# A change to a kernel

A Trainium2 kernel in raw Bass. Each change is traced through the code before it is run; then its result is given, and at the end why.

## The inputs

The reference program's inputs, by name, type and shape:

~~~text
x: float32 [8, 128, 512]
itok_B_9_3973: int32 [8]
condB_codebook: float32 [8]
L0_cond_conv_w: float32 [1, 1, 5]
L0_ffn_w_gate: float32 [1376, 512]
L0_ffn_w_up: float32 [1376, 512]
L0_ffn_w_down: float32 [512, 1376]
L1_cond_weight: float32 [512, 512]
L1_cond_scale_log: float32 [512, 4, 1]
L1_cond_lora_A: float32 [64, 512]
L1_cond_lora_B: float32 [512, 64]
L1_ffn_W_base: float32 [512, 512]
L1_ffn_b_base: float32 [512]
L1_ffn_lora_A: float32 [16, 8, 512]
L1_ffn_lora_B: float32 [16, 512, 8]
L1_ffn_router_W: float32 [16, 512]
L1_ffn_router_b: float32 [16]
L1_ffn_domain_prior: float32 [16]
L1_ffn_active: int32 [4]
~~~

## The kernel

This version passes the check below. Parts that the changes do not touch are left out, as marked.

~~~python
from contextlib import ExitStack
import concourse.bass as bass
from concourse import mybir
F32 = mybir.dt.float32
F32R = mybir.dt.float32r
BF16 = mybir.dt.bfloat16
I16 = mybir.dt.int16
I32 = mybir.dt.int32
ALU = mybir.AluOpType
ACT = mybir.ActivationFunctionType
AX = mybir.AxisListType
P = 128
NB, E, H = 8, 128, 512
F = 1376
KH = H // P
KF = -(-F // P)
FL = F - (KF - 1) * P
CHUNKS = [(0, 464), (464, 464), (928, 448)]
NC = len(CHUNKS)
NCB = 8
NT = NCB - 1
GROUP = 128
RANK0 = 64
LORA0_FACTOR = 32.0 / RANK0
NE, NACT, RK = 16, 4, 8
ZC = NACT * RK
ZL = ZC + NACT
ZS = 3 * ZC + 2
TAPS = 5
SMALL = NCB + TAPS + NB + NACT
NW = float(F * H)
QMAX = 127.0
EPS = 1e-5
ROUND = 1.5 * 2 ** 23
WARM_UP = 3
ROW_BLOCKS = (0, 2, 1, 3)
DOWN_PARTS = [(0, 3, P), (3, 3, P), (6, 2, P), (8, 2, P), (KF - 1, 1, FL)]
DOWN_BY_ACT = (0, 2, 3, 4)
def build(nc, x, small, w_gate_t, w_up_t, w_down_t, cond_w, scale_log, lora0, w_base_t, b_base,
          lora1, router, out):
    with ExitStack() as ctx:
        def sb(name, shape, dt=F32):
            return ctx.enter_context(nc.sbuf_tensor(name, shape, dt))
        def sem(name):
            return ctx.enter_context(nc.semaphore(name))
        bank = [ctx.enter_context(nc.psum_tensor(f"bank{i}", [P, 512], F32)) for i in range(8)]
        bank_hT = [bank[0][:].bitcast(BF16), bank[1][:].bitcast(BF16)]
        bank_down = bank[2]
        bank_xT = bank[3][:].bitcast(BF16)
        bank_zt = [bank[3], bank[1]]
        bank_zr = bank[3]
        bank_zs = [bank[3], bank[1]]
        bank_m = [bank[7], bank[6], bank[0], bank[1]]
        bank_ms = bank[2]
        bank_delta = bank[0:4]
        bank_cb = bank[4:8]
        bank_sel = bank[0]
        bank_b = bank[1]
        bank_conv = bank[2][:, 0:NB]
        bank_total = [bank[3][:, 0:KH], bank[5][:, 0:KH], bank[1][:, 0:len(DOWN_PARTS)]]
        bank_warm = bank[4]
        bank_g = [bank[4], bank[6]]
        bank_u = [bank[5], bank[7]]
        bank_y = [bank[i] for i in (4, 5, 6, 7, 2, 0, 4, 5)]
        xs = sb("xs", [P, NB, H])
        raw = [sb("raw_gate_down", [P, KF * H]), sb("raw_up", [P, KH * F])]
        raw_gate = raw[0][:, 0:KH * F].rearrange("p (k f) -> p k f", k=KH)
        raw_up = raw[1][:, :].rearrange("p (k f) -> p k f", k=KH)
        raw_down = raw[0][:, :].rearrange("p (j h) -> p j h", j=KF)
        cond = sb("cond", [P, KH, H])
        wbt = sb("wbt", [P, KH, H])
        lora_sb = sb("lora_sb", [P, 2, H])
        lora_a, lora_bt = lora_sb[0:RANK0, 0, :], lora_sb[0:RANK0, 1, :]
        slog = sb("slog", [P, KH, KH])
        small_sb = sb("small_sb", [P, SMALL])
        cb = small_sb[:, 0:NCB]
        cw = small_sb[:, NCB:NCB + TAPS]
        len_i = small_sb[:, NCB + TAPS:NCB + TAPS + NB].bitcast(I32)
        act_i = small_sb[:, NCB + TAPS + NB:SMALL].bitcast(I32)
        l1ab = sb("l1ab", [NE * RK, 2, H])
        l1a, l1b = l1ab[:, 0, :], l1ab[:, 1, :]
        rwp = sb("rwp", [NE, H + 2])
        rw, pr = rwp[:, 0:H], rwp[:, H:H + 2]
        bb = sb("bb", [1, H])
        t_iota = sb("t_iota", [P, H])
        diff = sb("diff", [P, P])
        pick = sb("pick", [P, NACT, RK])
        part = sb("part", [P, 1])
        ident = sb("ident", [P, P])
        ident_b = sb("ident_b", [P, P], BF16)
        fold_two = sb("fold_two", [P, ZL])
        fold_tmp = sb("fold_tmp", [P, ZL])
        ones = sb("ones", [P, P])
        bias_rows = sb("bias_rows", [1, ZS])
        low_row = sb("low_row", [P, 1])
        sign_row = sb("sign_row", [P, 1])
        tmp_row = sb("tmp_row", [P, 1])
        two_row = sb("two_row", [P, 1])
        cbm = sb("cbm", [P, 4])
        cbn = sb("cbn", [P, NCB])
        th = sb("th", [P, NT])
        step = sb("step", [P, NT])
        step_h = sb("step_h", [P, NT], F32R)
        step_l = sb("step_l", [P, NT])
        diag_h = sb("diag_h", [P, NB, P], F32R)
        diag_l = sb("diag_l", [P, NT, P], F32R)
        scl = sb("scl", [P, KH, KH])
        scl_inv = sb("scl_inv", [P, KH, KH])
        delta = sb("delta", [P, KH, H])
        fr = sb("fr", [P, 4, KH * H], F32R)
        mask = [fr[:, i, :].rearrange("p (k h) -> p k h", k=KH) for i in range(4)]
        x1t_h = fr[:, 0:2, :].rearrange("p a (b k e) -> p (a b) k e", b=4, k=KH)
        x1t_l = fr[:, 2:4, :].rearrange("p a (b k e) -> p (a b) k e", b=4, k=KH)
        table_use = sb("table_use", [P, 1])
        junk = sb("junk", [P, H])
        act_f = sb("act_f", [P, NACT])
        act_n = sb("act_n", [P, NACT])
        act8 = sb("act8", [P, NACT])
        sel_er = sb("sel_er", [P, ZS])
        sel_e = sb("sel_e", [NE, NACT])
# ... lines 121 to 124 left out
        b_high = fr[0:ZS, 3, 3 * H:4 * H]
        b_stack = sb("b_stack", [ZS, H], F32R)
        len_f = sb("len_f", [P, NB])
        len_r = sb("len_r", [P, NB])
# ... lines 129 to 138 left out
        s_u = sb("s_u", [P, NB])
        wsum = sb("wsum", [P, 3, len(DOWN_PARTS)])
        wtot = sb("wtot", [P, 3])
        wscale = sb("wscale", [P, 3])
# ... lines 143 to 182 left out
        zz_h = diag_l[:].rearrange("p t c -> p (t c)")[:, 0:NB * ZC].rearrange("p (b c) -> p b c", b=NB)
        zt = diag_h[0:ZS, :, :]
        ld_small, ld_lora, ld_slog, ld_exp = sem("ld_small"), sem("ld_lora"), sem("ld_slog"), sem("ld_exp")
        ld_cond = [sem(f"ld_cond{k}") for k in range(KH)]
# ... lines 187 to 189 left out
        ld_up = [sem(f"ld_up{k}") for k in range(KH)]
        ld_down = [sem(f"ld_down{i}") for i in range(len(DOWN_PARTS))]
        stored = sem("stored")
        iota_done = sem("iota_done")
        ident_done = sem("ident_done")
# ... lines 195 to 209 left out
        b_done = sem("b_done")
# ... lines 211 to 239 left out
        msh_done = sem("msh_done")
        msl_done = sem("msl_done")
        m_out = sem("m_out")
        mh_done = sem("mh_done")
        ml_done = sem("ml_done")
        xq_done = sem("xq_done")
        xt_ps = sem("xt_ps")
        xt_done = sem("xt_done")
        gu_ps = sem("gu_ps")
        silu_done = sem("silu_done")
        hmul_done = sem("hmul_done")
        hscale_done = sem("hscale_done")
        hint_done = sem("hint_done")
        hb_done = sem("hb_done")
        ht_ps = sem("ht_ps")
        ht_done = sem("ht_done")
        down_ps = sem("down_ps")
        x1_done = sem("x1_done")
        x1t_ps = sem("x1t_ps")
        x1h_done = sem("x1h_done")
        x1l_done = sem("x1l_done")
        zlt_ps = sem("zlt_ps")
        zlt_done = sem("zlt_done")
        zl_ps = sem("zl_ps")
        lmax_done = sem("lmax_done")
        ex_done = sem("ex_done")
        zs_done = sem("zs_done")
        zt_ps = sem("zt_ps")
        zt_done = sem("zt_done")
        y_ps = sem("y_ps")
        res_done = sem("res_done")
        dve_chain = sem("dve_chain")
        def chunk_no(b, c):
            return NC * b + c
        block = ctx.enter_context(nc.Block())
        @block.sync
        def _(sp):
            cond_v = cond_w.rearrange("(k p) h -> p k h", p=P)
            for k in range(KH):
                sp.dma_start(cond[:, k, :], cond_v[:, k, :]).then_inc(ld_cond[k], 16)
            sp.dma_start(l1ab[:], lora1).then_inc(ld_exp, 16)
            sp.dma_start(rwp[:], router).then_inc(ld_exp, 16)
            sp.dma_start(bb[:], b_base).then_inc(ld_exp, 16)
            sp.dma_start(wbt[:], w_base_t.rearrange("(k p) c -> p k c", p=P)).then_inc(ld_wbase, 16)
            for b in range(NB):
                sp.dma_start(xs[:, b, :], x[b]).then_inc(ld_x[b], 16)
            gate_v = w_gate_t.rearrange("(k p) f -> p k f", p=P)
            up_v = w_up_t.rearrange("(k p) f -> p k f", p=P)
            for k in range(KH):
                sp.dma_start(raw_gate[:, k, :], gate_v[:, k, :]).then_inc(ld_gate[k], 16)
            for k in range(KH):
                sp.dma_start(raw_up[:, k, :], up_v[:, k, :]).then_inc(ld_up[k], 16)
            sp.wait_ge(tern_out, NC)
            for i, (j0, n, rows) in enumerate(DOWN_PARTS):
                src = w_down_t[j0 * P:j0 * P + (n - 1) * P + rows, :].rearrange("(j p) h -> p j h", p=rows)
                sp.dma_start(raw_down[0:rows, j0:j0 + n, :], src).then_inc(ld_down[i], 16)
            for b in range(NB):
                sp.wait_ge(res_done, b + 1)
                sp.dma_start(out[b], xs[:, b, :]).then_inc(stored, 16)
            sp.wait_ge(stored, 16 * NB)
        @block.gpsimd
        def _(pool):
            pool.iota(diff[:], [[-1, P]], 0, 1, allow_small_or_imprecise_dtypes=True).then_inc(iota_done, 1)
            pool.iota(pick[:], [[0, NACT], [-1, RK]], 0, 1, allow_small_or_imprecise_dtypes=True).then_inc(iota_done, 1)
            pool.iota(part[:], [[0, 1]], 0, 1, allow_small_or_imprecise_dtypes=True).then_inc(iota_done, 1)
            pool.memset(sel_er[:], 0.0).then_inc(iota_done, 1)
            pool.iota(t_iota[:], [[1, H]], 0, 0, allow_small_or_imprecise_dtypes=True).then_inc(iota_done, 1)
            pool.memset(ones[:], 1.0).then_inc(iota_done, 1)
            pool.memset(bias_rows[:], 1.0).then_inc(iota_done, 1)
            pool.wait_ge(iota_done, 7)
            pool.memset(bias_rows[:, 0:3 * ZC], 0.0).then_inc(iota_done, 2)
            pool.tensor_scalar(low_row[:], part[:], float(2 * ZC), None, ALU.is_ge).then_inc(rows_done, 1)
            pool.tensor_scalar(tmp_row[:], part[:], float(3 * ZC), None, ALU.is_equal).then_inc(rows_done, 1)
            pool.wait_ge(rows_done, 2)
            pool.tensor_tensor(low_row[:], low_row[:], tmp_row[:], ALU.subtract).then_inc(rows_done, 1)
            pool.wait_ge(rows_done, 3)
            pool.tensor_scalar(sign_row[:], low_row[:], -2.0, 1.0, ALU.mult, ALU.add).then_inc(rows_done, 1)
            pool.tensor_scalar(two_row[:], part[:], float(3 * ZC), 1.0, ALU.is_lt, ALU.add).then_inc(rows_done, 1)
            pool.tensor_scalar(fold_two[:], diff[:, 0:ZL], 0.0, None, ALU.is_equal).then_inc(rows_done, 1)
            pool.tensor_scalar(fold_tmp[:], diff[:, 0:ZL], float(ZL), None, ALU.is_equal).then_inc(rows_done, 1)
            pool.wait_ge(rows_done, 7)
            pool.tensor_tensor(fold_two[:], fold_two[:], fold_tmp[:], ALU.add).then_inc(rows_done, 1)
            for k in range(0, KH, 2):
                pool.wait_ge(norm_step, k + 1)
                v = cond[:, k, :].rearrange("p (g i) -> p g i", g=KH)
                pool.tensor_tensor(v, v, scl_inv[:, k, :].unsqueeze(2).broadcast_to([P, KH, GROUP]),
                                   ALU.mult).then_inc(norm_done, 1)
            pool.wait_ge(ld_small, 16)
            pool.tensor_scalar(band[:], diff[:], -2.0, cw[:, 0:1], ALU.is_equal, ALU.mult).then_inc(band_step, 1)
            for i in range(1, TAPS):
                pool.tensor_scalar(band_t[:], diff[:], float(i - 2), cw[:, i:i + 1], ALU.is_equal,
                                   ALU.mult).then_inc(band_step, 1)
                pool.wait_ge(band_step, 2 * i)
                pool.tensor_tensor(band[:], band[:], band_t[:], ALU.add)\
                    .then_inc(band_step if i < TAPS - 1 else band_done, 1)
                if i < TAPS - 1:
                    pool.wait_ge(band_step, 2 * i + 1)
            pool.wait_ge(ch_done, 1)
            pool.tensor_tensor(m_l[:], wbt[:], m_h[:].bitcast(F32), ALU.subtract)\
                .then_inc(cl_done, 1)
            pool.wait_ge(delta_done, KH)
            for k in range(0, KH, 2):
                pool.wait_ge(value_done, k + 1)
                pool.tensor_tensor(cond[:, k, :], cond[:, k, :], delta[:, k, :], ALU.add).then_inc(weff_even, 1)
            for k in range(0, KH, 2):
                pool.wait_ge(wh_done, ROW_BLOCKS.index(k) + 1)
                pool.tensor_tensor(w_l[:, k, :], cond[:, k, :], w_h[:, k, :].bitcast(F32),
                                   ALU.subtract).then_inc(wl_even, 1)
            pool.wait_ge(xq_done, 1)
            for b in range(1, NB):
                pool.wait_ge(qx_done, 1 + b // 2)
                if b >= 2:
                    pool.wait_ge(xq_done, b)
                pool.tensor_scalar(junk[:], xs[:, b, :], gate[:, b:b + 1], qx[:, b:b + 1],
                                   ALU.mult, ALU.mult).then_inc(xf_done, 1)
                pool.wait_ge(xf_done, b)
                if b >= 2:
                    pool.wait_ge(xt_ps, b - 1)
                pool.tensor_scalar(xq_b[:, b % 2, :], junk[:], ROUND, ROUND, ALU.add,
                                   ALU.subtract).then_inc(xq_done, 1)
            for k in range(KH):
# ... lines 361 to 364 left out
        def _(act):
# ... lines 366 to 372 left out
            def diagonals(i):
                act.activation(diag_h[:, i, :], ident[:], ACT.Copy,
                               scale=step_h[:, i:i + 1].bitcast(F32)).then_inc(diag_done, 1)
                act.activation(diag_l[:, i, :], ident[:], ACT.Copy, scale=step_l[:, i:i + 1]).then_inc(diag_done, 1)
# ... lines 377 to 389 left out
            def weight_sum(i, k, src, rows=P):
                n = src.shape[1] * (src.shape[2] if len(src.shape) > 2 else 1)
                dst = junk_a[0:rows, 0:n]
                if k > 0:
                    act.wait_ge(wsum_done[i], k)
                elif i > 0:
                    act.wait_ge(wsum_done[i - 1], KH)
                if len(src.shape) > 2:
                    dst = dst.rearrange("p (j h) -> p j h", j=src.shape[1])
                act.activation(dst, src, ACT.Abs, accum_out=wsum[0:rows, i, k:k + 1]).then_inc(wsum_done[i], 1)
# ... lines 400 to 403 left out
            def weight_sum_up(k):
                act.wait_ge(ld_up[k], 16)
                weight_sum(1, k, raw_up[:, k, :])
            def rounded_chunk(i, c):
                n = i * NC + c
                f0, w = CHUNKS[c]
                act.wait_ge(winv_done, i + 1)
                if n >= 2:
                    act.wait_ge(tern_out, n - 1)
                src = (raw_gate, raw_up)[i]
                act.activation(tern_i[:, n % 2, 0:KH * w].rearrange("p (k f) -> p k f", k=KH),
                               src[:, :, f0:f0 + w], ACT.Copy, scale=winv[:, i:i + 1]).then_inc(tern_int, 1)
            weight_sum_up(0)
            for n, k in enumerate(ROW_BLOCKS):
                act.wait_ge(*((weff_even, k // 2 + 1) if k % 2 == 0 else (weff_odd, k // 2 + 1)))
                act.activation(w_h[:, k, :], cond[:, k, :], ACT.Copy).then_inc(wh_done, 1)
# ... lines 420 to 433 left out
            def x_evacuate(b):
                act.wait_ge(xt_ps, b + 1)
                if b >= 2:
                    act.wait_ge(gu_ps, NC * (b - 1))
                act.activation(xq_t[:, b % 2, :, :], bank_xT[:, 0:H].rearrange("p (k e) -> p k e", k=KH),
                               ACT.Copy).then_inc(xt_done, 1)
# ... lines 440 to 446 left out
            def weight_sum_down(i):
                j0, n, rows = DOWN_PARTS[i]
                act.wait_ge(ld_down[i], 16)
                weight_sum(2, i, raw_down[0:rows, j0:j0 + n, :], rows)
            def rounded_down(i):
                j0, n, rows = DOWN_PARTS[i]
                act.wait_ge(winv_done, 3)
                act.wait_ge(tern_out, 2 * NC + max(i - 1, 0))
                act.activation(tern_i[0:rows, i % 2, 0:n * H].rearrange("p (k f) -> p k f", k=n),
                               raw_down[0:rows, j0:j0 + n, :], ACT.Copy,
                               scale=winv[0:rows, 2:3]).then_inc(tern_int, 1)
            def silu_chunk(b, c):
                n = chunk_no(b, c)
                w = CHUNKS[c][1]
                act.wait_ge(gu_ps, n + 1)
                if n >= 2:
                    act.wait_ge(hmul_done, n - 1)
                act.activation(silu[:, n % 2, 0:w], bank_g[n % 2][:, 0:w], ACT.Silu,
                               scale=s_g[:, b:b + 1]).then_inc(silu_done, 1)
            def hidden_round(b):
                act.wait_ge(hscale_done, b + 1)
                if b >= 2:
                    act.wait_ge(hb_done, b - 1)
                act.activation(h_i[:, b % 2, :], hbuf[b % 2], ACT.Copy,
                               scale=hq[:, b:b + 1]).then_inc(hint_done, 1)
            def hidden_evacuate(b):
                for half, (j0, j1) in enumerate(((0, 6), (6, KF - 1))):
                    act.wait_ge(ht_ps, 2 * b + half + 1)
                    if b >= 2 and half == 0:
                        act.wait_ge(down_ps, b - 1)
                    src = bank_hT[half]
                    if half == 1:
                        act.activation(h_t[0:FL, b % 2, KF - 1, :], src[0:FL, (j1 - j0) * P:(j1 - j0 + 1) * P],
                                       ACT.Copy).then_inc(ht_done, 1)
                    act.activation(h_t[:, b % 2, j0:j1, :],
                                   src[:, 0:(j1 - j0) * P].rearrange("p (j e) -> p j e", e=P),
                                   ACT.Copy).then_inc(ht_done, 1)
            def m_high(k):
                act.wait_ge(m_out, k + 1)
                act.activation(m_h[:, k, :], m_full[:, k, :], ACT.Copy).then_inc(mh_done, 1)
            def x1_high(b):
                act.wait_ge(x1t_ps, b + 1)
                act.activation(x1t_h[:, b, :, :], bank_down[:].rearrange("p (k e) -> p k e", k=KH),
                               ACT.Copy).then_inc(x1h_done, 1)
# ... lines 491 to 533 left out
            for i in range(2):
                act.wait_ge(zt_ps, i + 1)
                act.activation(zt[:, 4 * i:4 * i + 4, :], bank_zs[i][0:ZS, :].rearrange("p (b e) -> p b e", b=4),
                               ACT.Copy).then_inc(zt_done, 1)
        @block.tensor
        def _(pe):
            def keep_clock(n):
                for i in range(n):
                    pe.matmul(bank_warm[:], ident[:], t_iota[:], start=True, stop=True)
            pe.wait_ge(ident_done, 2)
            pe.wait_ge(iota_done, 6)
            keep_clock(WARM_UP)
            pe.wait_ge(lora_scaled, 1)
            for k in range(KH):
                pe.matmul(bank_delta[k][:], lora_bt[:, k * P:(k + 1) * P], lora_a,
                          start=True, stop=True).then_inc(delta_ps, 1)
            keep_clock(WARM_UP)
            def weight_total(i, dst, parts):
                pe.wait_ge(wsum_done[i], parts)
                pe.matmul(dst, ones[:], wsum[:, i, 0:parts], start=True, stop=True).then_inc(wtot_ps, 1)
            def selection(k):
                if k == 0:
                    pe.wait_ge(sel_done, 2)
                    pe.wait_ge(ld_exp, 48)
                if k < KH:
                    pe.matmul(bank_sel[:, k * ZL:k * ZL + ZC], l1a[:, k * P:(k + 1) * P], sel_er[:, 0:ZC],
                              start=True, stop=True)
                    pe.matmul(bank_sel[:, k * ZL + ZC:(k + 1) * ZL], rw[:, k * P:(k + 1) * P], sel_e[:],
                              start=True, stop=True)
                else:
                    for i in range(2):
                        mm = pe.matmul(bank_sel[:, KH * ZL + i * NACT:KH * ZL + (i + 1) * NACT], pr_bc[:, i, :],
                                       sel_e[:], start=True, stop=True)
                    mm.then_inc(sel_ps, 1)
            pe.wait_ge(delta_done, KH)
            def codebook(t, k):
                pe.matmul(bank_cb[k][:], diag_h[:, t, :], mask[t % 4][:, k, :], start=(t == 0), stop=False)
                return pe.matmul(bank_cb[k][:], diag_l[:, t, :], mask[t % 4][:, k, :], start=False,
                                 stop=(t == NT - 1))
            for t in range(4):
# ... lines 574 to 589 left out
            pe.wait_ge(delta_done, 2)
            pe.matmul(bank_b[0:ZS, :], sel_er[:], l1b, start=True, stop=False)
            pe.matmul(bank_b[0:ZS, :], bias_rows[:], bb[:], start=False, stop=True).then_inc(b_ps, 1)
            def x_transposes(b):
                pe.wait_ge(xq_done, b + 1)
                pe.wait_ge(ident_done, 2)
                if b == 0:
                    pe.wait_ge(wtot_read, 1)
                else:
                    pe.wait_ge(xt_done, b)
                for k in range(KH):
                    mm = pe.transpose(bank_xT[:, k * P:(k + 1) * P], xq_b[:, b % 2, k * P:(k + 1) * P],
                                      ident_b[:])
                mm.then_inc(xt_ps, 1)
# ... lines 604 to 607 left out
            def fold(k):
                n = 0
                for w, c in ((w_h, m_h), (w_h, m_l), (w_l, m_h)):
                    for i, o in enumerate(ROW_BLOCKS):
                        if k == 0 and w is w_h:
                            pe.wait_ge(wh_done, i + 1)
                        elif k == 0:
                            pe.wait_ge((wl_even, wl_odd)[o % 2], o // 2 + 1)
                        mm = pe.matmul(bank_m[k][:], w[:, o, k * P:(k + 1) * P], c[:, o, :],
                                       start=(n == 0), stop=(n == 3 * KH - 1))
                        n += 1
                mm.then_inc(fold_ps, 1)
            for k in range(KH):
                if k == 1:
                    pe.wait_ge(band_done, 1)
                    pe.wait_ge(ymean_done, 1)
                    pe.matmul(bank_conv, band[:], ymean[:], start=True, stop=True).then_inc(conv_ps, 1)
                if k == 2:
                    pe.wait_ge(sel_read, 3)
# ... lines 627 to 631 left out
            def last_columns(dst, high, low):
                for k in range(KH):
                    if k < KH - 1:
                        pe.matmul(dst[0:2 * ZL, :], m_s[:, k, :], high(k), start=(k == 0), stop=False)
                    pe.matmul(dst[0:ZL, :], m_s[:, k, 0:ZL], low(k), start=False, stop=False)
                return pe.matmul(dst[0:2 * ZL, :], m_s[:, KH - 1, :], high(KH - 1), start=False, stop=True)
            pe.wait_ge(yexp_done, 1)
            last_columns(bank_ms, lambda o: w_h[:, o, :], lambda o: w_l[:, o, :]).then_inc(mst_ps, 1)
            x_transposes(0)
            def fold_last_columns():
                pe.wait_ge(mst_done, 1)
                pe.wait_ge(rows_done, 8)
                for k in range(KH):
                    mm = pe.matmul(bank_ms[:, k * ZL:(k + 1) * ZL], ms_t[:, k * P:(k + 1) * P],
                                   fold_two[0:2 * ZL, :], start=True, stop=True)
                mm.then_inc(folds_ps, 1)
            def gate_up(b, c):
                n = chunk_no(b, c)
                f0, w = CHUNKS[c]
                if c == 0:
                    pe.wait_ge(xt_done, b + 1)
                if b == 0:
                    pe.wait_ge(tern_out, NC + c + 1)
                if n == 0:
                    pe.wait_ge(wtot_read, 2)
                if n == 1:
                    pe.wait_ge(m_out, 2)
                if n >= 2:
                    pe.wait_ge(silu_done, n - 1)
                    pe.wait_ge(hmul_done, n - 1)
                for dst, w_t in ((bank_g[n % 2], tern_g), (bank_u[n % 2], tern_u)):
                    for k in range(KH):
                        mm = pe.matmul(dst[:, 0:w], xq_t[:, b % 2, k, :], w_t[:, k, f0:f0 + w],
                                       start=(k == 0), stop=(k == KH - 1))
                mm.then_inc(gu_ps, 1)
            def hidden_transposes(b):
                pe.wait_ge(hb_done, b + 1)
                for half, (j0, j1) in enumerate(((0, 6), (6, KF))):
                    if b == 0:
                        pe.wait_ge(m_out, KH)
                        pe.wait_ge(wtot_read, 3)
                    else:
                        pe.wait_ge(ht_done, 3 * (b - 1) + 1 + 2 * half)
                    for j in range(j0, j1):
                        rows = P if j < KF - 1 else FL
                        mm = pe.transpose(bank_hT[half][0:rows, (j - j0) * P:(j - j0 + 1) * P],
                                          h_b[:, b % 2, j * P:j * P + rows], ident_b[:])
                    mm.then_inc(ht_ps, 1)
            def down(b):
                if b == 0:
                    pe.wait_ge(msl_done, 1)
                else:
                    pe.wait_ge(x1l_done, b)
                pe.wait_ge(ht_done, 3 * (b + 1))
                firsts = [part[0] for part in DOWN_PARTS]
                for j in range(KF):
                    rows = P if j < KF - 1 else FL
                    if b == 0 and j in firsts:
                        pe.wait_ge(tern_out, 2 * NC + firsts.index(j) + 1)
                    mm = pe.matmul(bank_down[:], h_t[0:rows, b % 2, j, :], tern_d[0:rows, j, :],
                                   start=(j == 0), stop=(j == KF - 1))
                mm.then_inc(down_ps, 1)
            def x1_transposes(b):
                pe.wait_ge(x1_done, b + 1)
                for k in range(KH):
                    mm = pe.transpose(bank_down[:, k * P:(k + 1) * P], xs[:, b, k * P:(k + 1) * P], ident[:])
                mm.then_inc(x1t_ps, 1)
            def z_logits(half):
                b0 = 4 * half
                pe.wait_ge(x1l_done, b0 + 4)
                if half == 0:
                    pe.wait_ge(xt_done, NB)
                else:
                    pe.wait_ge(ht_done, 3 * NB)
                last_columns(bank_zt[half], lambda k: x1t_h[:, b0:b0 + 4, k, :],
                             lambda k: x1t_l[:, b0:b0 + 4, k, :]).then_inc(zlt_ps, 1)
            def z_rows():
                pe.wait_ge(zlt_done, 2)
                for b in range(NB):
                    mm = pe.matmul(bank_zr[:, b * ZL:(b + 1) * ZL], zlt[:, b * P:(b + 1) * P],
                                   fold_two[0:2 * ZL, :], start=True, stop=True)
                mm.then_inc(zl_ps, 1)
            def layer1(b):
                if b < 4:
                    n = chunk_no(NB - 1, NC - 1) - (1 if b // 2 != (NC * NB - 1) % 2 else 0)
                    pe.wait_ge(silu_done, n + 1)
                    pe.wait_ge(hmul_done, n + 1)
                elif b == 4:
                    pe.wait_ge(x1l_done, NB)
                elif b == 5:
                    pe.wait_ge(ht_done, 3 * NB)
                else:
                    pe.wait_ge(res_done, b - 5)
                pe.wait_ge(x1l_done, b + 1)
                if b == 0:
                    pe.wait_ge(ml_done, KH)
                n = 0
                for k in range(KH):
                    for a, m in ((x1t_h, m_h), (x1t_h, m_l), (x1t_l, m_h)):
                        pe.matmul(bank_y[b][:], a[:, b, k, :], m[:, k, :], start=(n == 0), stop=False)
                        n += 1
            def experts(b):
                pe.wait_ge(zt_done, b // 4 + 1)
                pe.wait_ge(b_done, 1)
                pe.matmul(bank_y[b][:], zt[:, b, :], b_stack[:], start=False, stop=True).then_inc(y_ps, 1)
            for b in range(NB):
                gate_up(b, 0)
                if b == 0:
                    fold_last_columns()
                if b >= 3:
                    x1_transposes(b - 2)
                gate_up(b, 1)
                if b == 1:
                    pe.wait_ge(m_out, KH)
                    weight_total(2, bank_total[2], len(DOWN_PARTS))
                if b == 2:
                    down(0)
                if b >= 1:
                    hidden_transposes(b - 1)
                if b + 1 < NB:
                    x_transposes(b + 1)
                if b == 2:
                    x1_transposes(0)
                gate_up(b, 2)
                if b >= 2:
                    down(b - 1)
            last = NB - 1
            layer1(0)
            x1_transposes(last - 1)
            hidden_transposes(last)
            layer1(1)
            down(last)
            layer1(2)
            x1_transposes(last)
            z_logits(0)
            z_logits(1)
            layer1(3)
            z_rows()
            layer1(4)
            layer1(5)
            pe.wait_ge(zs_done, 1)
            for b in range(NB):
                mm = pe.transpose(bank_zs[b // 4][0:ZS, (b % 4) * P:(b % 4 + 1) * P], zstack[:, b, :], ident[:])
                if b % 4 == 3:
                    mm.then_inc(zt_ps, 1)
            for b in range(NB):
                if b >= 6:
                    layer1(b)
                experts(b)
        @block.vector
        def _(dve):
            links = [0]
            def link(ins):
                links[0] += 1
                ins.then_inc(dve_chain, 1)
                dve.wait_ge(dve_chain, links[0])
            dve.memset(wsum[:], 0.0).then_inc(eps_done, 1)
            link(dve.memset(eps12[:], 1e-12))
            dve.wait_ge(iota_done, 1)
            dve.tensor_scalar(ident[:], diff[:], 0.0, None, ALU.is_equal).then_inc(ident_done, 1)
            dve.tensor_scalar(ident_b[:], diff[:], 0.0, None, ALU.is_equal).then_inc(ident_done, 1)
            dve.wait_ge(ld_small, 16)
            link(dve.tensor_reduce(cbm[:, 0:1], cb, AX.X, ALU.max, apply_absolute_value=True))
            link(dve.tensor_scalar(cbm[:, 1:2], cbm[:, 0:1], 1e-8, None, ALU.max))
            link(dve.reciprocal(cbm[:, 2:3], cbm[:, 1:2]))
            link(dve.tensor_scalar(cbn[:], cb, cbm[:, 2:3], None, ALU.mult))
            link(dve.tensor_tensor(th[:], cbn[:, 0:NT], cbn[:, 1:NCB], ALU.add))
            dve.tensor_tensor(step[:], cbn[:, 1:NCB], cbn[:, 0:NT], ALU.subtract)
            link(dve.tensor_scalar(th[:], th[:], 0.5, None, ALU.mult))
            def t(i):
                return th[:, i:i + 1]
            link(dve.tensor_copy(step_h[:], step[:]))
            dve.tensor_tensor(step_l[:], step[:], step_h[:].bitcast(F32), ALU.subtract).then_inc(step_done, 1)
            dve.tensor_tensor(t(1), t(1), t(3), ALU.min)
            link(dve.tensor_tensor(t(5), t(5), t(3), ALU.max))
            dve.tensor_tensor(t(0), t(0), t(1), ALU.min)
            dve.tensor_tensor(t(6), t(6), t(5), ALU.max)
            dve.tensor_scalar(t(2), t(2), t(1), t(3), ALU.max, ALU.min)
            link(dve.tensor_scalar(t(4), t(4), t(3), t(5), ALU.max, ALU.min))
            link(dve.tensor_copy(act_f[:], act_i))
            dve.tensor_scalar(act_n[:], act_f[:], 0.0, float(NE), ALU.is_lt, ALU.mult)
            link(dve.tensor_copy(len_f[:], len_i))
            link(dve.tensor_tensor(act_f[:], act_f[:], act_n[:], ALU.add))
            link(dve.tensor_scalar(act_f[:], act_f[:], 0.0, float(NE - 1), ALU.max, ALU.min))
            dve.reciprocal(len_r[:], len_f[:])
            link(dve.tensor_scalar(act8[:], act_f[:], float(RK), None, ALU.mult))
            dve.wait_ge(iota_done, 4)
            act8_rep = act8[:].unsqueeze(2).broadcast_to([P, NACT, RK])
            for i in range(3):
                dve.tensor_tensor(sel_er[:, i * ZC:(i + 1) * ZC].rearrange("p (a r) -> p a r", a=NACT),
                                  pick[:], act8_rep, ALU.is_equal)
            dve.tensor_tensor(sel_e[:], part[0:NE, 0:1].broadcast_to([NE, NACT]), act_f[0:NE, :],
                              ALU.is_equal).then_inc(sel_done, 1)
            dve.wait_ge(scl_done, 1)
            link(dve.reciprocal(scl_inv[:], scl[:]))
            for k in range(KH):
                dve.wait_ge(delta_ps, k + 1)
                dve.wait_ge(ld_cond[k], 16)
                dve.tensor_tensor(cond[:, k, :], bank_delta[k][:], cond[:, k, :], ALU.add).then_inc(norm_step, 1)
                if k % 2 == 1:
                    dve.wait_ge(norm_step, k + 1)
                    v = cond[:, k, :].rearrange("p (g i) -> p g i", g=KH)
                    dve.tensor_tensor(v, v, scl_inv[:, k, :].unsqueeze(2).broadcast_to([P, KH, GROUP]),
                                      ALU.mult).then_inc(norm_done, 1)
                if k == 1:
# ... lines 837 to 839 left out
            def x_sum(b):
                dve.wait_ge(ld_x[b], 16)
                link(dve.scalar_tensor_tensor(junk[:], t_iota[:], len_f[:, b:b + 1], xs[:, b, :], ALU.is_lt,
                                              ALU.mult, accum_out=ysum[:, b:b + 1]))
            for i in range(NT):
# ... lines 845 to 850 left out
            def weight_scale(i, src):
                dve.wait_ge(wtot_ps, i + 1)
                dve.tensor_reduce(wtot[:, i:i + 1], src, AX.X, ALU.add).then_inc(wtot_read, 1)
                dve.wait_ge(wtot_read, i + 1)
                link(dve.tensor_scalar(wscale[:, i:i + 1], wtot[:, i:i + 1], 1.0 / NW, EPS, ALU.mult, ALU.max))
                dve.tensor_scalar(w127[:, i:i + 1], wscale[:, i:i + 1], 1.0 / QMAX, None, ALU.mult)
                dve.reciprocal(winv[:, i:i + 1], wscale[:, i:i + 1]).then_inc(winv_done, 1)
                dve.wait_ge(winv_done, i + 1)
            def ternary(i, dst, src, n_before, rows=P, rounded_by_act=0):
                n = src.shape[1] * src.shape[2]
                tmp = tern_i[0:rows, n_before % 2, 0:n].rearrange("p (k f) -> p k f", k=src.shape[1])
                if rounded_by_act:
                    dve.wait_ge(tern_int, rounded_by_act)
                else:
                    if n_before >= 1:
                        dve.wait_ge(tern_out, n_before)
                    link(dve.tensor_scalar(tmp, src, winv[0:rows, i:i + 1], None, ALU.mult))
                dve.tensor_scalar(dst, tmp, 1.0, -1.0, ALU.min, ALU.max).then_inc(tern_out, 1)
            def x_max(b0, b1):
                link(dve.tensor_reduce(rmax[:, b0:b1], xs[:, b0:b1, :], AX.X, ALU.max, apply_absolute_value=True))
            def ternary_chunk(i, c, rounded_by_act=0):
                f0, w = CHUNKS[c]
                ternary(i, (tern_g, tern_u)[i][:, :, f0:f0 + w], (raw_gate, raw_up)[i][:, :, f0:f0 + w],
                        i * NC + c, rounded_by_act=rounded_by_act)
            for k in range(KH):
# ... lines 876 to 878 left out
                dve.scalar_tensor_tensor(v, bank_cb[k][:].rearrange("p (g i) -> p g i", g=KH), cbn[:, 0:1],
                                         scl[:, k, :].unsqueeze(2).broadcast_to([P, KH, GROUP]),
                                         ALU.add, ALU.mult).then_inc(value_done, 1)
            dve.wait_ge(delta_done, KH)
            dve.wait_ge(value_done, KH)
            for k in range(1, KH, 2):
                dve.tensor_tensor(cond[:, k, :], cond[:, k, :], delta[:, k, :], ALU.add).then_inc(weff_odd, 1)
            for i, k in enumerate(ROW_BLOCKS):
                if k % 2 == 1:
                    dve.wait_ge(wh_done, i + 1)
# ... lines 889 to 907 left out
            def x_scales(b0, b1):
                o = slice(b0, b1)
                link(dve.tensor_tensor(arow[:, o], rmax[:, o], gate[:, o], ALU.mult))
                link(dve.tensor_scalar(arow[:, o], arow[:, o], EPS, None, ALU.max))
                link(dve.reciprocal(qx[:, o], arow[:, o]))
                dve.tensor_scalar(s_g[:, o], arow[:, o], w127[:, 0:1], None, ALU.mult)
                dve.tensor_scalar(s_u[:, o], arow[:, o], w127[:, 1:2], None, ALU.mult)
                dve.tensor_scalar(qx[:, o], qx[:, o], QMAX, None, ALU.mult).then_inc(qx_done, 1)
                dve.wait_ge(qx_done, 1 + b0 // 2)
            dve.wait_ge(yexp_done, 1)
            link(dve.tensor_scalar(yexp[:], yexp[:], 1.0, None, ALU.add))
            link(dve.reciprocal(gate[:], yexp[:]))
            x_scales(0, 2)
            def x_quantise(b):
                link(dve.tensor_scalar(xq_i[:, b % 2, :], xs[:, b, :], gate[:, b:b + 1], qx[:, b:b + 1],
                                       ALU.mult, ALU.mult))
                dve.tensor_copy(xq_b[:, b % 2, :], xq_i[:, b % 2, :]).then_inc(xq_done, 1)
# ... lines 925 to 927 left out
            def stacked_b():
                dve.wait_ge(b_full_done, 1)
                dve.wait_ge(rows_done, 5)
                link(dve.tensor_copy(b_high, b_full[:]))
                link(dve.tensor_scalar(b_full[:], b_full[:], low_row[0:ZS, :], None, ALU.mult))
                dve.scalar_tensor_tensor(b_stack[:], b_high.bitcast(F32), sign_row[0:ZS, :], b_full[:],
                                         ALU.mult, ALU.add).then_inc(b_done, 1)
                dve.wait_ge(lp_done, 1)
                link(dve.tensor_tensor(log_prior[:], log_prior[:], lg[:, 1, :], ALU.add))
            x_max(2, 4)
            x_scales(2, 4)
            def ternary_down(i):
                j0, n, rows = DOWN_PARTS[i]
                ternary(2, tern_d[0:rows, j0:j0 + n, :], raw_down[0:rows, j0:j0 + n, :], 2 * NC + i,
                        rows, rounded_by_act=4 + DOWN_BY_ACT.index(i) if i in DOWN_BY_ACT else 0)
            def hidden_chunk(b, c):
# ... lines 944 to 953 left out
                dve.wait_ge(hmul_done, n + 1)
                link(dve.tensor_reduce(hmax[:, b % 2, c:c + 1], hs, AX.X, ALU.max, apply_absolute_value=True))
            def hidden_scale(b):
                o = slice(b, b + 1)
                link(dve.tensor_reduce(hred[:, o], hmax[:, b % 2, :], AX.X, ALU.max))
                link(dve.tensor_scalar(harow[:, o], hred[:, o], s_u[:, o], EPS, ALU.mult, ALU.max))
                link(dve.reciprocal(hrec[:, o], harow[:, o]))
                dve.tensor_scalar(hq[:, o], hrec[:, o], QMAX, s_u[:, o], ALU.mult, ALU.mult)\
                    .then_inc(hscale_done, 1)
            def hidden_bf16(b):
                dve.wait_ge(hint_done, b + 1)
                if b >= 2:
                    dve.wait_ge(ht_ps, 2 * (b - 1))
                dve.tensor_copy(h_b[:, b % 2, :], h_i[:, b % 2, :]).then_inc(hb_done, 1)
            def residual(b):
                o = slice(b, b + 1)
                link(dve.tensor_scalar(s_d[:, o], harow[:, o], w127[:, 2:3], None, ALU.mult))
                dve.wait_ge(down_ps, b + 1)
                dve.scalar_tensor_tensor(xs[:, b, :], bank_down[:], s_d[:, o], xs[:, b, :],
                                         ALU.mult, ALU.add).then_inc(x1_done, 1)
            def x1_low(b):
                dve.wait_ge(x1h_done, b + 1)
                dve.tensor_tensor(x1t_l[:, b, :, :], bank_down[:].rearrange("p (k e) -> p k e", k=KH),
                                  x1t_h[:, b, :, :].bitcast(F32), ALU.subtract).then_inc(x1l_done, 1)
# ... lines 978 to 983 left out
                    hidden_chunk(b, 0)
                if b == 0:
                    dve.wait_ge(msh_done, 1)
                    dve.tensor_tensor(ms_l, bank_ms[:, 0:KH * ZL].rearrange("p (k c) -> p k c", k=KH),
                                      ms_h.bitcast(F32), ALU.subtract).then_inc(msl_done, 1)
                if b == 1:
                    ternary_down(0)
                if b >= 3:
                    x1_low(b - 2)
                if b < NB:
                    hidden_chunk(b, 1)
                if b == 2:
                    x1_low(0)
                    x_scales(4, 6)
                if b == 1:
                    ternary_down(1)
                    ternary_down(2)
                if b < NB:
                    hidden_chunk(b, 2)
                    hidden_scale(b)
                if b == 0:
                    x_max(5, 6)
                    weight_scale(2, bank_total[2])
                if b == 1:
                    ternary_down(3)
                    ternary_down(4)
                    x_max(4, 5)
                if 2 <= b <= NB:
                    residual(b - 1)
                if b == 2:
                    x_max(6, NB)
                    x_scales(6, NB)
                if b == 5:
                    stacked_b()
            dve.wait_ge(ml_done, KH)
            dve.wait_ge(zl_ps, 1)
            link(dve.tensor_copy(zl[:], bank_zr[:, 0:NB * ZL].rearrange("p (b c) -> p b c", b=NB)))
            link(dve.tensor_tensor(lg[:], zl[:, :, ZC:ZL], log_prior[:].unsqueeze(1).broadcast_to([P, NB, NACT]),
                                   ALU.add))
            link(dve.tensor_reduce(lmax[:], lg[:], AX.X, ALU.max))
            dve.tensor_tensor(lg[:], lg[:], lmax[:].unsqueeze(2).broadcast_to([P, NB, NACT]),
                              ALU.subtract).then_inc(lmax_done, 1)
            dve.wait_ge(ex_done, 1)
            link(dve.tensor_reduce(esum[:], ex[:], AX.X, ALU.add))
            link(dve.reciprocal(esum[:], esum[:]))
            link(dve.tensor_tensor(alpha[:], ex[:], esum[:].unsqueeze(2).broadcast_to([P, NB, NACT]), ALU.mult))
            for a in range(NACT):
                ins = dve.tensor_tensor(zz[:, :, a * RK:(a + 1) * RK], zl[:, :, a * RK:(a + 1) * RK],
                                        alpha[:, :, a:a + 1].broadcast_to([P, NB, RK]), ALU.mult)
            link(ins)
            link(dve.tensor_copy(zz_h[:], zz[:]))
            dve.memset(zstack[:, :, 3 * ZC:ZS], 1.0)
            high = zz_h[:].bitcast(F32)
            dve.tensor_copy(zstack[:, :, 0:ZC], high)
            dve.tensor_copy(zstack[:, :, 2 * ZC:3 * ZC], high)
            dve.tensor_tensor(zstack[:, :, ZC:2 * ZC], zz[:], high, ALU.subtract).then_inc(zs_done, 1)
            for b in range(NB):
                dve.wait_ge(y_ps, b + 1)
                dve.tensor_tensor(xs[:, b, :], bank_y[b][:], xs[:, b, :], ALU.add).then_inc(res_done, 1)
def kernel(x, itok_B_9_3973, condB_codebook, L0_cond_conv_w, L0_ffn_w_gate, L0_ffn_w_up, L0_ffn_w_down,
           L1_cond_weight, L1_cond_scale_log, L1_cond_lora_A, L1_cond_lora_B, L1_ffn_W_base, L1_ffn_b_base,
           L1_ffn_lora_A, L1_ffn_lora_B, L1_ffn_router_W, L1_ffn_router_b, L1_ffn_domain_prior, L1_ffn_active):
    import numpy as np
    import concourse.bacc as bacc
    from concourse.bass_utils import run_bass_kernel_spmd
    n = np.asarray
    layout = {
        "x": n(x),
        "small": np.concatenate([n(condB_codebook), n(L0_cond_conv_w).reshape(TAPS),
                                 n(itok_B_9_3973).view(np.float32), n(L1_ffn_active).view(np.float32)]),
        "w_gate_t": n(L0_ffn_w_gate).T,
        "w_up_t": n(L0_ffn_w_up).T,
        "w_down_t": n(L0_ffn_w_down).T,
        "cond_w": n(L1_cond_weight),
        "scale_log": n(L1_cond_scale_log).reshape(KH, P, KH).transpose(1, 0, 2),
        "lora0": np.stack([n(L1_cond_lora_A), n(L1_cond_lora_B).T], axis=1),
        "w_base_t": n(L1_ffn_W_base).T,
        "b_base": n(L1_ffn_b_base).reshape(1, H),
        "lora1": np.stack([n(L1_ffn_lora_A).reshape(NE * RK, H),
                           n(L1_ffn_lora_B).transpose(0, 2, 1).reshape(NE * RK, H)], axis=1),
        "router": np.concatenate([n(L1_ffn_router_W), n(L1_ffn_domain_prior).reshape(NE, 1),
                                  n(L1_ffn_router_b).reshape(NE, 1)], axis=1),
    }
    nc = bacc.Bacc("TRN2", target_bir_lowering=False, num_devices=1)
    arrays, args = {}, {}
    for name, a in layout.items():
        a = np.ascontiguousarray(a)
        arrays[f"in_{name}"] = a
        args[name] = nc.dram_tensor(f"in_{name}", a.shape, mybir.dt.from_np(a.dtype), kind="ExternalInput").ap()
    args["out"] = nc.dram_tensor("out_x", (NB, E, H), F32, kind="ExternalOutput").ap()
    build(nc, **args)
    r = run_bass_kernel_spmd(nc, [arrays], core_ids=[0])
    return r.results[0]["out_x"]
~~~

## The check

Each version is built for the chip and then run in the instruction-level simulator with its race detector on. The run must end, and the outputs must be finite and agree with the reference within bounds. A version can fail by a data race, a semaphore race, a deadlock, NaN or inf, wrong values, a read of memory that it has not written, or a refusal by the build. The simulator fills memory that was never written with NaN and refuses most reads of bytes that still belong to an earlier tile. The race detector takes semaphore waits and drains, with what follows from them, as order. Queue order serves between TensorE's matmuls and transposes, except in the row-tile case below; on another engine it does not order a compute instruction's write after an earlier compute instruction's read, whatever the distance. It also counts as data races, when nothing orders them, two engines on one PSUM bank and 32-partition quadrant, reads included; two matmuls from different row tiles of one tiling mode into one bank and quadrant; and two Pool instructions in which different Q7 cores both read or both write the same 16 partitions, the cores being counted from each operand's start partition. A wait on an engine's compute instruction covers its earlier compute instructions. Most reads of SBUF or PSUM bytes last written under another tensor's name are refused, padding included.

## Change 1, to the kernel above

~~~diff
--- before.py
+++ after.py
@@ -35,6 +35,7 @@
 WARM_UP = 3
 ROW_BLOCKS = (0, 2, 1, 3)
 DOWN_PARTS = [(0, 3, P), (3, 3, P), (6, 2, P), (8, 2, P), (KF - 1, 1, FL)]
+RESULTS = [(b, 0, H) for b in range(NB - 1)] + [(NB - 1, 0, H // 2), (NB - 1, H // 2, H)]
 DOWN_BY_ACT = (0, 2, 3, 4)
 def build(nc, x, small, w_gate_t, w_up_t, w_down_t, cond_w, scale_log, lora0, w_base_t, b_base,
           lora1, router, out):
@@ -61,7 +62,7 @@
         bank_warm = bank[4]
         bank_g = [bank[4], bank[6]]
         bank_u = [bank[5], bank[7]]
-        bank_y = [bank[i] for i in (4, 5, 6, 7, 2, 0, 4, 5)]
+        bank_y = [bank[i] for i in (4, 5, 6, 7, 2, 0, 4, 5, 6)]
         xs = sb("xs", [P, NB, H])
         raw = [sb("raw_gate_down", [P, KF * H]), sb("raw_up", [P, KH * F])]
         raw_gate = raw[0][:, 0:KH * F].rearrange("p (k f) -> p k f", k=KH)
@@ -293,10 +294,10 @@
             for i, (j0, n, rows) in enumerate(DOWN_PARTS):
                 src = w_down_t[j0 * P:j0 * P + (n - 1) * P + rows, :].rearrange("(j p) h -> p j h", p=rows)
                 sp.dma_start(raw_down[0:rows, j0:j0 + n, :], src).then_inc(ld_down[i], 16)
-            for b in range(NB):
-                sp.wait_ge(res_done, b + 1)
-                sp.dma_start(out[b], xs[:, b, :]).then_inc(stored, 16)
-            sp.wait_ge(stored, 16 * NB)
+            for n, (b, h0, h1) in enumerate(RESULTS):
+                sp.wait_ge(res_done, n + 1)
+                sp.dma_start(out[b, :, h0:h1], xs[:, b, h0:h1]).then_inc(stored, 16)
+            sp.wait_ge(stored, 16 * len(RESULTS))
         @block.gpsimd
         def _(pool):
             pool.iota(diff[:], [[-1, P]], 0, 1, allow_small_or_imprecise_dtypes=True).then_inc(iota_done, 1)
@@ -711,7 +712,8 @@
                     mm = pe.matmul(bank_zr[:, b * ZL:(b + 1) * ZL], zlt[:, b * P:(b + 1) * P],
                                    fold_two[0:2 * ZL, :], start=True, stop=True)
                 mm.then_inc(zl_ps, 1)
-            def layer1(b):
+            def layer1(n_res):
+                b, h0, h1 = RESULTS[n_res]
                 if b < 4:
                     n = chunk_no(NB - 1, NC - 1) - (1 if b // 2 != (NC * NB - 1) % 2 else 0)
                     pe.wait_ge(silu_done, n + 1)
@@ -721,19 +723,21 @@
                 elif b == 5:
                     pe.wait_ge(ht_done, 3 * NB)
                 else:
-                    pe.wait_ge(res_done, b - 5)
+                    pe.wait_ge(res_done, n_res - 5)
                 pe.wait_ge(x1l_done, b + 1)
                 if b == 0:
                     pe.wait_ge(ml_done, KH)
                 n = 0
                 for k in range(KH):
                     for a, m in ((x1t_h, m_h), (x1t_h, m_l), (x1t_l, m_h)):
-                        pe.matmul(bank_y[b][:], a[:, b, k, :], m[:, k, :], start=(n == 0), stop=False)
+                        pe.matmul(bank_y[n_res][:, h0:h1], a[:, b, k, :], m[:, k, h0:h1], start=(n == 0), stop=False)
                         n += 1
-            def experts(b):
+            def experts(n_res):
+                b, h0, h1 = RESULTS[n_res]
                 pe.wait_ge(zt_done, b // 4 + 1)
                 pe.wait_ge(b_done, 1)
-                pe.matmul(bank_y[b][:], zt[:, b, :], b_stack[:], start=False, stop=True).then_inc(y_ps, 1)
+                pe.matmul(bank_y[n_res][:, h0:h1], zt[:, b, :], b_stack[:, h0:h1], start=False,
+                          stop=True).then_inc(y_ps, 1)
             for b in range(NB):
                 gate_up(b, 0)
                 if b == 0:
@@ -774,10 +778,10 @@
                 mm = pe.transpose(bank_zs[b // 4][0:ZS, (b % 4) * P:(b % 4 + 1) * P], zstack[:, b, :], ident[:])
                 if b % 4 == 3:
                     mm.then_inc(zt_ps, 1)
-            for b in range(NB):
-                if b >= 6:
-                    layer1(b)
-                experts(b)
+            for n in range(len(RESULTS)):
+                if n >= 6:
+                    layer1(n)
+                experts(n)
         @block.vector
         def _(dve):
             links = [0]
@@ -1037,9 +1041,10 @@
             dve.tensor_copy(zstack[:, :, 0:ZC], high)
             dve.tensor_copy(zstack[:, :, 2 * ZC:3 * ZC], high)
             dve.tensor_tensor(zstack[:, :, ZC:2 * ZC], zz[:], high, ALU.subtract).then_inc(zs_done, 1)
-            for b in range(NB):
-                dve.wait_ge(y_ps, b + 1)
-                dve.tensor_tensor(xs[:, b, :], bank_y[b][:], xs[:, b, :], ALU.add).then_inc(res_done, 1)
+            for n, (b, h0, h1) in enumerate(RESULTS):
+                dve.wait_ge(y_ps, n + 1)
+                dve.tensor_tensor(xs[:, b, h0:h1], bank_y[n][:, h0:h1], xs[:, b, h0:h1],
+                                  ALU.add).then_inc(res_done, 1)
 def kernel(x, itok_B_9_3973, condB_codebook, L0_cond_conv_w, L0_ffn_w_gate, L0_ffn_w_up, L0_ffn_w_down,
            L1_cond_weight, L1_cond_scale_log, L1_cond_lora_A, L1_cond_lora_B, L1_ffn_W_base, L1_ffn_b_base,
            L1_ffn_lora_A, L1_ffn_lora_B, L1_ffn_router_W, L1_ffn_router_b, L1_ffn_domain_prior, L1_ffn_active):
~~~

### Trace

1. The hunks in order.
 - `RESULTS`, a new module constant: seven triples (b, 0, 512) for b = 0..6, then (7, 0, 256) and (7, 256, 512). Length 9.
 - `bank_y` gains a ninth entry, bank 6.
 - sync: nine stores, each waiting `res_done` n+1 and incrementing `stored`. The last wait is 16 * 9 = 144.
 - `layer1(n_res)`: unpacks b, h0, h1. Its recycle wait becomes `res_done, n_res - 5`, and output and moving operand are sliced h0:h1.
 - `experts(n_res)`: the same slicing on the bank and on `b_stack`, with `y_ps` incremented once per result.
 - final tensor loop: nine trips, `layer1(n)` for n >= 6.
 - final vector loop: nine adds over column slices, with `res_done` incremented nine times.

2. Names and scopes. `RESULTS` sits after `NB, E, H` and `P`, so `range(NB - 1)` and `H // 2` resolve. Does the local `n` inside `layer1` disturb `n_res`? The body assigns `n = chunk_no(...)` and later `n = 0`, but the wait uses `n_res - 5` and the bank is `bank_y[n_res]`. The outer loop's `n` belongs to the enclosing function, while the inner one is local because it is assigned there. The two do not mix. `experts` assigns no n.

3. Early calls of `layer1`. The code calls `layer1(0)` to `layer1(5)` by literal number. `RESULTS[0..5]` gives b = 0..5 with h0:h1 = 0:512, so banks 4, 5, 6, 7, 2, 0 and all waits are as in the version before. For example, n_res = 2 gives b // 2 = 1, (24 - 1) % 2 = 1, n = 23, and waits for 24 of `silu_done` and `hmul_done`, which release banks 6 and 7.

4. Last tensor trips, by hand. The `experts` of trips 0..5 raise `y_ps` to 6.
 - n = 6: b = 6, goes to the `else`, waits `res_done >= 1`. Bank 4 was last read by vector result 0, whose increment is the first.
 - n = 7: b = 7, waits `res_done >= 2`. `bank_y[7]` is bank 5, the bank of result 1, read by the add that brings `res_done` to 2.
 - n = 8: b = 7, waits `res_done >= 3`. `bank_y[8]` is bank 6, the bank of result 2, whose add brings `res_done` to 3.
 Had the expression stayed `b - 5`, n = 8 would have waited only for 2, but the changed line reads `pe.wait_ge(res_done, n_res - 5)`.

5. Bank conflicts between tensor and vector at the tail. While the tensor engine writes bank 6 for n = 8, vector may still be on results 3 to 7. These lie in banks 7, 2, 0, 4, 5, none of which is 6. While it writes bank 5 for n = 7, vector may be on results 2 to 6, in banks 6, 7, 2, 0, 4; none is 5. For n = 6 in bank 4, vector may be on results 1 to 5, in banks 5, 6, 7, 2, 0. ScalarE's PSUM work ends with the `zt` evacuations from banks 3 and 1, touching none of these. No pair shares a bank.

6. The written-bits. Could the two halves of b = 7 clear each other? They stand in separate banks, 5 and 6. In bank 5 the first of twelve matmuls has `start=(n == 0)`; the page "PSUM — Partial Sum Buffer" of the Trainium skill says that such a matmul clears the bits of the whole bank over the written quadrants and overwrites its own columns. The eleven others, and the experts matmul with `start=False`, use the same columns 0:256 and accumulate. Bank 6 does the same at 256:512. No other group is open there: result 2 of bank 6 closed with `experts(2)` and was read. The unwritten halves keep old data that vector does not read, since its slice is `bank_y[n][:, h0:h1]`.

7. Operands. For n = 8 the output is [128, 256] fp32, bytes 1024 to 2047 of one bank, so it stays inside. The moving `m[:, k, 256:512]` is [128, 256] and the stationary `a[:, 7, k, :]` is [128, 128], matching in contraction. The experts matmul has `zt[:, 7, :]` of [98, 128] and `b_stack[:, 256:512]` of [98, 256]. The type is float32r on both sides as before, with an even width and unit step. Both contractions start at partition 0 and span more than 64 rows, so no smaller row tile arises from the slicing. Nothing here is newly illegal.

8. Values. Column h of the result depends on column h of `m_h`, `m_l` and `b_stack` only, so two halves compute the same sums as one full matmul, in the same order over k. The three products per k and the expert term occur in both halves. `experts(7)` and `experts(8)` wait `zt_done` for 7 // 4 + 1 = 2, which the two ScalarE evacuations reach. `b_done` is 1 by `stacked_b`. Coverage of batch 7: 0:256 plus 256:512, complete.

9. Deadlock. Tensor n = 8 needs `res_done` 3, which needs `y_ps` 3, given by `experts(2)` six trips earlier. Vector trip 8 needs `y_ps` 9, given by `experts(8)`. Sync trip 8 needs `res_done` 9, given by vector trip 8. Producer counts: nine `y_ps`, nine `res_done`, nine stores. No wait asks for more than is produced.

10. Vector and the stores. Does the store of result 7 race with vector's add for result 8? The store reads `xs[:, 7, 0:256]`, and the add reads and writes `xs[:, 7, 256:512]`: disjoint bytes in every partition. The store of the second half waits for `res_done` 9, after its add. The add is in place at equal addresses within one instruction. Its input was written by `residual(7)` on vector; `y_ps` follows the `x1l_done` wait in `layer1`, and that chain passes through `x1t_ps`, which follows `x1_done` 8. This order holds for both halves. The transposes that read `xs[:, 7, :]` on the tensor engine precede the same `y_ps`, so the write is ordered after them.

11. The shared `stored` semaphore. The DMA page of the Trainium skill warns that two DMAs on one semaphore can satisfy an intermediate wait early. The only wait is `sp.wait_ge(stored, 16 * len(RESULTS))`, 144, the full total of nine increments of 16, so it can be met in only one way. Destinations `out[7, :, 0:256]` and `out[7, :, 256:512]` are disjoint, so the two stores need no order. Each row run is 1024 bytes, with a contiguous last dimension and 128 partitions outermost.

12. Semaphore race on `res_done` and `y_ps`. Each has a single incrementing engine: vector for `res_done`, tensor for `y_ps`. Matmuls complete in order by the TensorE page, so `y_ps` n+1 means result n. The vector queue is strict FIFO, so `res_done` n+1 covers the adds before it. Thresholds rise in steps of one.

13. Left-out lines. The ScalarE part before the `zt` evacuations and part of `hidden_chunk` are not shown; neither is touched by the diff. SBUF gains nothing.

14. Weighing. No step leaves a fault. The riskiest new access is the start matmul of result 8 into bank 6 against vector's read of result 2; `pe.wait_ge(res_done, n_res - 5)`, 3 for n_res = 8, orders it. The forecast is that the version passes, with small remaining doubt about unseen lines.

Verdict before the run: it passes the check (chance of passing: 95 in 100).

### Result

The version passed the check.

## Why change 1 passed

A near version failed with a data race:

~~~text
PsumBankConflict: PSUM bank conflict (core 0): DVE READ(bank5) and the earlier PE WRITE(bank5) both use PSUM bank 5, partitions 0-31, and nothing orders them: the earlier instruction is PE instruction #723 and engine DVE is only synchronized with PE instructions through #710.
Prior Instruction I-1482 :  PE Matmult wait:S[b_done]>=1 out=[dt.float32@bank5_set+256:[[512, 128], [1, 256]]] in=[dt.float32r@b_stack_set+256:[[512, 98], [1, 256]], dt.float32r@diag_h_set+896:[[1024, 98], [1, 128]]] start_tensor_calc=False stop_tensor_calc=True tile_size=(128, 128) tile_position=(0, 0)  update:S[y_ps]++1
[cut]
~~~

From that version to this one (the hunks that bear on the fault; 2 others are left out):

~~~diff
--- before.py
+++ after.py
@@ -63,5 +63,5 @@
         bank_g = [bank[4], bank[6]]
         bank_u = [bank[5], bank[7]]
-        bank_y = [bank[i] for i in (4, 5, 6, 7, 2, 0, 4, 5)]
+        bank_y = [bank[i] for i in (4, 5, 6, 7, 2, 0, 4, 5, 6)]
         xs = sb("xs", [P, NB, H])
         raw = [sb("raw_gate_down", [P, KF * H]), sb("raw_up", [P, KH * F])]
@@ -723,5 +724,5 @@
                     pe.wait_ge(ht_done, 3 * NB)
                 else:
-                    pe.wait_ge(res_done, b - 5)
+                    pe.wait_ge(res_done, n_res - 5)
                 pe.wait_ge(x1l_done, b + 1)
                 if b == 0:
@@ -730,10 +731,11 @@
                 for k in range(KH):
                     for a, m in ((x1t_h, m_h), (x1t_h, m_l), (x1t_l, m_h)):
-                        pe.matmul(bank_y[b][:, h0:h1], a[:, b, k, :], m[:, k, h0:h1], start=(n == 0), stop=False)
+                        pe.matmul(bank_y[n_res][:, h0:h1], a[:, b, k, :], m[:, k, h0:h1], start=(n == 0), stop=False)
                         n += 1
-            def experts(b, h0=0, h1=H):
+            def experts(n_res):
+                b, h0, h1 = RESULTS[n_res]
                 pe.wait_ge(zt_done, b // 4 + 1)
                 pe.wait_ge(b_done, 1)
-                pe.matmul(bank_y[b][:, h0:h1], zt[:, b, :], b_stack[:, h0:h1], start=False,
+                pe.matmul(bank_y[n_res][:, h0:h1], zt[:, b, :], b_stack[:, h0:h1], start=False,
                           stop=True).then_inc(y_ps, 1)
             for b in range(NB):
@@ -1042,5 +1044,5 @@
             for n, (b, h0, h1) in enumerate(RESULTS):
                 dve.wait_ge(y_ps, n + 1)
-                dve.tensor_tensor(xs[:, b, h0:h1], bank_y[b][:, h0:h1], xs[:, b, h0:h1],
+                dve.tensor_tensor(xs[:, b, h0:h1], bank_y[n][:, h0:h1], xs[:, b, h0:h1],
                                   ALU.add).then_inc(res_done, 1)
 def kernel(x, itok_B_9_3973, condB_codebook, L0_cond_conv_w, L0_ffn_w_gate, L0_ffn_w_up, L0_ffn_w_down,
~~~

The place most easily broken is the second half of batch 7. Its thirteen matmuls are issued right after those of the first half, while VectorE may still be adding the first half from PSUM.

Two things keep it right. `bank_y` has a ninth entry, so result 7 uses bank 5 and result 8 uses bank 6. The recycle wait is `pe.wait_ge(res_done, n_res - 5)`, which is 3 for result 8, and the third add is the one that reads bank 6.

The near version indexed `bank_y[b]` and waited for `b - 5`. Both halves then wrote bank 5 after `res_done` 2, in different columns. The message shows PE #723 writing `bank5_set+256` with `b_stack_set+256`: the `experts` matmul of the second half. VectorE was synchronized only through #710, likely the first half's `experts`, since twelve `layer1` matmuls and one `experts` make the thirteen instructions from #711 to #723. The conflicting read is likely the first half's add, released by `y_ps` 8.

The rule is stated by the check and by the PSUM page of the Trainium skill: two engines on one bank and 32-partition quadrant conflict, disjoint columns included.

On a chip. No chip run of this version is shown, and a pass in the simulator leaves that open.

The trace in hindsight. The forecast was right. Steps 4 and 5 decided it: `res_done` 1, 2 and 3 free banks 4, 5 and 6, and while result 8 is written, the adds of results 3 to 7 use banks 7, 2, 0, 4 and 5. Step 4 tested a leftover `b - 5` wait but not a leftover `bank_y[b]`, which was the other part of the near version's fault. The pass settles, for the simulator, the doubt of step 14 about unseen lines, and the operand legality in step 7. Step 11's early-count warning stays harmless by the code: the one wait on `stored` is for the full 144.

To carry over. When one result is split into column pieces that another engine drains separately, check either that the writes and the drains are ordered or that consecutive pieces use different PSUM banks, with bank index and recycle wait both counting pieces, because disjoint columns of one bank still conflict when nothing orders the accesses.
